# Deepening the attention pipeline: probability exchange in pairs of groups, with the value products and projection several trips behind the scores

A Trainium2 kernel in raw Bass, reviewed for correctness before it was run.

## The reference

~~~python
import numpy as np
import jax
import jax.numpy as jnp
def _softmax(x, axis=-1):
    return jax.nn.softmax(x, axis=axis)
def _gelu(x):
    return jax.nn.gelu(x, approximate=True)
def _silu(x):
    return jax.nn.silu(x)
def _sigmoid(x):
    return jax.nn.sigmoid(x)
def _layernorm(x, axis=-1, eps=1e-05):
    m = jnp.mean(x, axis=axis, keepdims=True)
    v = jnp.var(x, axis=axis, keepdims=True)
    return (x - m) / jnp.sqrt(v + eps)
def _scatter_add(tgt, idx, src, axis=0):
    return tgt.at[idx].add(src)
def _segment_sum(src, seg, n):
    return jax.ops.segment_sum(src, seg, n)
kernel_name = 'mk_prb_d1_jaxref_r8_8e6943'
def setup_inputs(seed: int=0):
    np.random.seed(seed)
    _w = jnp.asarray
    def _L0_attn_setup():
        import jax, jax.numpy as jnp
        import numpy as np
        N_HEADS = 16
        HEAD_DIM = 64
        ROPE_THETA = 10000.0
        def _rope_cos_sin(seq_len, dim, theta):
            inv_freq = 1.0 / theta ** (jnp.arange(0, dim, 2, dtype=jnp.float32) / dim)
            pos = jnp.arange(seq_len, dtype=jnp.float32)
            freqs = pos[:, None] * inv_freq[None, :]
            emb = jnp.concatenate([freqs, freqs], axis=-1)
            return (jnp.cos(emb), jnp.sin(emb))
        def _rotate_half(x):
            d = x.shape[-1] // 2
            return jnp.concatenate([-x[..., d:], x[..., :d]], axis=-1)
        key = jax.random.key(seed)
        ks = jax.random.split(key, 6)
        B, S, D_MODEL, LATENT = (1, 512, 128, 64)
        q_dim = N_HEADS * HEAD_DIM
        sd = lambda fan_in: 1.0 / np.sqrt(fan_in)
        return {'x': jax.random.normal(ks[0], (B, S, D_MODEL), jnp.float32), 'wq': jax.random.normal(ks[1], (q_dim, D_MODEL), jnp.float32) * sd(D_MODEL), 'w_kv_down': jax.random.normal(ks[2], (LATENT, D_MODEL), jnp.float32) * sd(D_MODEL), 'w_k_up': jax.random.normal(ks[3], (q_dim, LATENT), jnp.float32) * sd(LATENT), 'w_v_up': jax.random.normal(ks[4], (q_dim, LATENT), jnp.float32) * sd(LATENT), 'wo': jax.random.normal(ks[5], (D_MODEL, q_dim), jnp.float32) * sd(q_dim)}
    _L0_attn_in = _L0_attn_setup()
    def _L0_ffn_setup():
        import jax, jax.numpy as jnp
        import numpy as np
        TOP_K = 4
        N_GROUP = 4
        TOPK_GROUP = 2
        ROUTED_SCALING = 2.5
        def _route(x, gate_weight):
            scores = jax.nn.sigmoid(x @ gate_weight.T)
            T, E = scores.shape
            gs = E // N_GROUP
            top2, _ = jax.lax.top_k(scores.reshape(T, N_GROUP, gs), 2)
            group_scores = top2.sum(-1)
            _, gidx = jax.lax.top_k(group_scores, TOPK_GROUP)
            gmask = jax.nn.one_hot(gidx, N_GROUP, dtype=jnp.float32).sum(1)
            smask = jnp.repeat(gmask, gs, axis=1) > 0.5
            masked = jnp.where(smask, scores, 0.0)
            topk_idx = jax.lax.top_k(masked, TOP_K)[1]
            topk_w = jnp.take_along_axis(scores, topk_idx, axis=1)
            topk_w = topk_w / (topk_w.sum(-1, keepdims=True) + 1e-20)
            topk_w = topk_w * ROUTED_SCALING
            combine = jnp.zeros((T, E), jnp.float32).at[jnp.arange(T)[:, None], topk_idx].add(topk_w)
            return combine
        key = jax.random.key(seed)
        ks = jax.random.split(key, 6)
        B, S, H = (2, 128, 128)
        E, I, Is = (16, 64, 256)
        g = lambda k, shape, scale: jax.random.normal(k, shape, dtype=jnp.float32) * scale
        return {'hidden_states': g(ks[0], (B, S, H), 1.0), 'gate_weight': g(ks[1], (E, H), 0.02), 'expert_up': g(ks[2], (E, H, I), 0.02), 'expert_down': g(ks[3], (E, I, H), 0.02), 'shared_up': g(ks[4], (H, Is), 0.02), 'shared_down': g(ks[5], (Is, H), 0.02)}
    _L0_ffn_in = _L0_ffn_setup()
    _d = {'L0_attn_x': _L0_attn_in['x'], 'L0_attn_wq': _L0_attn_in['wq'], 'L0_attn_w_kv_down': _L0_attn_in['w_kv_down'], 'L0_attn_w_k_up': _L0_attn_in['w_k_up'], 'L0_attn_w_v_up': _L0_attn_in['w_v_up'], 'L0_attn_wo': _L0_attn_in['wo'], 'L0_ffn_gate_weight': _L0_ffn_in['gate_weight'], 'L0_ffn_expert_up': _L0_ffn_in['expert_up'], 'L0_ffn_expert_down': _L0_ffn_in['expert_down'], 'L0_ffn_shared_up': _L0_ffn_in['shared_up'], 'L0_ffn_shared_down': _L0_ffn_in['shared_down']}
    _x0 = _d['L0_attn_x']
    _d['L0_attn_x'] = jax.random.normal(jax.random.fold_in(jax.random.key(seed), 1), (2, 1024, 128), dtype=_x0.dtype)
    del _x0
    return _d
def reference(L0_attn_x, L0_attn_wq, L0_attn_w_kv_down, L0_attn_w_k_up, L0_attn_w_v_up, L0_attn_wo, L0_ffn_gate_weight, L0_ffn_expert_up, L0_ffn_expert_down, L0_ffn_shared_up, L0_ffn_shared_down):
    def _L0_attn_ref(x, wq, w_kv_down, w_k_up, w_v_up, wo):
        import jax, jax.numpy as jnp
        import numpy as np
        N_HEADS = 16
        HEAD_DIM = 64
        ROPE_THETA = 10000.0
        def _rope_cos_sin(seq_len, dim, theta):
            inv_freq = 1.0 / theta ** (jnp.arange(0, dim, 2, dtype=jnp.float32) / dim)
            pos = jnp.arange(seq_len, dtype=jnp.float32)
            freqs = pos[:, None] * inv_freq[None, :]
            emb = jnp.concatenate([freqs, freqs], axis=-1)
            return (jnp.cos(emb), jnp.sin(emb))
        def _rotate_half(x):
            d = x.shape[-1] // 2
            return jnp.concatenate([-x[..., d:], x[..., :d]], axis=-1)
        B, S, _ = x.shape
        H, D = (N_HEADS, HEAD_DIM)
        q = jnp.einsum('bsd,qd->bsq', x, wq).reshape(B, S, H, D).transpose(0, 2, 1, 3)
        kv_latent = jnp.einsum('bsd,ld->bsl', x, w_kv_down)
        k = jnp.einsum('bsl,ql->bsq', kv_latent, w_k_up).reshape(B, S, H, D).transpose(0, 2, 1, 3)
        v = jnp.einsum('bsl,ql->bsq', kv_latent, w_v_up).reshape(B, S, H, D).transpose(0, 2, 1, 3)
        cos, sin = _rope_cos_sin(S, D, ROPE_THETA)
        cos = cos[None, None]
        sin = sin[None, None]
        q = q * cos + _rotate_half(q) * sin
        k = k * cos + _rotate_half(k) * sin
        scores = jnp.einsum('bhsd,bhtd->bhst', q, k) / jnp.sqrt(jnp.float32(D))
        causal = jnp.triu(jnp.full((S, S), -jnp.inf, dtype=jnp.float32), k=1)
        scores = scores + causal[None, None]
        probs = jax.nn.softmax(scores.astype(jnp.float32), axis=-1).astype(q.dtype)
        out = jnp.einsum('bhst,bhtd->bhsd', probs, v)
        out = out.transpose(0, 2, 1, 3).reshape(B, S, H * D)
        return jnp.einsum('bsq,dq->bsd', out, wo)
    def _L0_ffn_ref(hidden_states, gate_weight, expert_up, expert_down, shared_up, shared_down):
        import jax, jax.numpy as jnp
        import numpy as np
        TOP_K = 4
        N_GROUP = 4
        TOPK_GROUP = 2
        ROUTED_SCALING = 2.5
        def _route(x, gate_weight):
            scores = jax.nn.sigmoid(x @ gate_weight.T)
            T, E = scores.shape
            gs = E // N_GROUP
            top2, _ = jax.lax.top_k(scores.reshape(T, N_GROUP, gs), 2)
            group_scores = top2.sum(-1)
            _, gidx = jax.lax.top_k(group_scores, TOPK_GROUP)
            gmask = jax.nn.one_hot(gidx, N_GROUP, dtype=jnp.float32).sum(1)
            smask = jnp.repeat(gmask, gs, axis=1) > 0.5
            masked = jnp.where(smask, scores, 0.0)
            topk_idx = jax.lax.top_k(masked, TOP_K)[1]
            topk_w = jnp.take_along_axis(scores, topk_idx, axis=1)
            topk_w = topk_w / (topk_w.sum(-1, keepdims=True) + 1e-20)
            topk_w = topk_w * ROUTED_SCALING
            combine = jnp.zeros((T, E), jnp.float32).at[jnp.arange(T)[:, None], topk_idx].add(topk_w)
            return combine
        B, S, H = hidden_states.shape
        x = hidden_states.reshape(-1, H)
        combine = _route(x.astype(jnp.float32), gate_weight)
        up = jnp.einsum('th,ehi->eti', x, expert_up)
        down = jnp.einsum('eti,eih->eth', jax.nn.silu(up), expert_down)
        moe_out = jnp.einsum('te,eth->th', combine, down)
        shared = jax.nn.silu(x @ shared_up) @ shared_down
        return (moe_out + shared).reshape(B, S, H)
    x = L0_attn_x
    xn = _layernorm(x, axis=-1)
    x = x + _L0_attn_ref(xn, L0_attn_wq, L0_attn_w_kv_down, L0_attn_w_k_up, L0_attn_w_v_up, L0_attn_wo) + _L0_ffn_ref(xn, L0_ffn_gate_weight, L0_ffn_expert_up, L0_ffn_expert_down, L0_ffn_shared_up, L0_ffn_shared_down)
    return x
_drawn_inputs = setup_inputs
def setup_inputs(seed=0):
    import zlib
    import numpy as np
    out = dict(_drawn_inputs(seed))
    spreads = {}
    factors = {}
    for name, (base, spread) in spreads.items():
        noise = np.random.default_rng([zlib.crc32(name.encode()), seed]).standard_normal(out[name].shape)
        drawn = base * np.exp(spread * noise) if base else spread * noise
        out[name] = jnp.asarray(drawn.astype(out[name].dtype))
    for name, factor in factors.items():
        out[name] = (out[name] * factor).astype(out[name].dtype)
    return out
~~~

## The kernel before

This version passed the check below.

Parts that the change does not touch are left out, as marked.

~~~python
from contextlib import ExitStack
import numpy as np
import concourse.bass as bass
from concourse import mybir
f32 = mybir.dt.float32
f32r = mybir.dt.float32r
bf16 = mybir.dt.bfloat16
ALU = mybir.AluOpType
ACT = mybir.ActivationFunctionType
AX = mybir.AxisListType
P = 128
B, S, D = 2, 1024, 128
HEADS, HD, LAT = 16, 64, 64
TILES = B * S // P
QB = S // P
QUADS = HEADS // 4
UNITS = B * QUADS
HALF = HD // 2
E, EI, SI = 16, 64, 256
CH = (E * EI + SI) // P
ECH = E * EI // P
GROUPS, TOPG, TOPK = 4, 2, 4
SCALING = 2.5
EPS = 1e-5
TB = 512
LONG, SHORT = [7, 6, 5, 4], [0, 1, 2, 3]
RING = 4
PAIRS = 2
GRPS = 4 * PAIRS * UNITS
FAST = 5
SLOW = 4
def unit_of(k):
    return k // 8
def pair_of(k):
    return k % 8 // 4
def blocks_of(k, r):
    return (LONG if r < 2 else SHORT)[k % 4] + 1
def ring_col(k, r):
    return k % RING * 4 + r
QW = S // 4
PIECES = 8
EARLY = 4
def pieces_at(k):
    if k == -1:
        return [8, 9, 10]
    if 0 <= k and k + 11 < PIECES * UNITS:
        return [k + 11]
    return []
def quarter(e):
    return slice(e % 4 * QW, e % 4 * QW + QW)
def rope_bank(e):
    return 6 + e % 2 if e < PIECES else 7
PAD = E // 2
BLOCKS = B * S // TB
PASSES, PASS_CH, DOWN_LAG = B * S // (2 * TB), 2 * ECH, 2
STACK = 16 * 4
READS = 16 * 4
def block_kernel(nc, x, wq, w_down, w_kup, w_vup, wo, gate, e_up, e_down, s_up, s_down,
                 c_rope, c_ident, c_mask, c_sel, c_lower, out):
    ctx = ExitStack()
    with ctx:
        def sb(name, shape, dt, into=ctx):
            return into.enter_context(nc.sbuf_tensor(name, shape, dt))
        def sem(name):
            return ctx.enter_context(nc.semaphore(name))
# ... lines 66 to 68 left out
        lT = sb("lT", [P, B * S], f32r)
        wqT = sb("wqT", [P, 2 * QUADS, P], f32)
        wkT = sb("wkT", [P, 2 * QUADS, 2, P], f32r)
        lat = sb("lat", [P, TILES, LAT], f32)
        mix = sb("mix", [P, HEADS // 2, P], f32)
# ... lines 74 to 76 left out
        prod = sb("prod", [P, 2, 2, 2, QW], f32)
        negmax = sb("negmax", [P, 4 * RING], f32)
        den = sb("den", [P, 4 * RING], f32)
        rden = sb("rden", [P, 4 * RING], f32)
        roped0 = sb("roped0", [P, 2, 2, S], f32)
        qk = [sb(f"qk{p}", [P, 2, S], f32) for p in range(PAIRS)]
        early = ExitStack()
        with early:
# ... lines 85 to 93 left out
            prefix = sb("prefix", [P, 2, TILES, PAD + E], f32, early)
            wq_raw = sb("wq_raw", [P, 2 * QUADS, D], f32, early)
            wk_raw = sb("wk_raw", [P, 2 * QUADS, 2, LAT], f32, early)
            wv_raw = sb("wv_raw", [P, HEADS // 2, LAT], f32, early)
            wo_raw = sb("wo_raw", [P, HEADS // 2, P], f32, early)
            woT = sb("woT", [P, HEADS // 2, P], f32, early)
            comb3 = sb("comb3", [P, TILES, P], bf16, early)
            sel_raw = sb("sel_raw", [P, ECH * P], f32, early)
            lower = sb("lower", [P, E, E], f32, early)
            mask_raw = sb("mask_raw", [P, P], f32, early)
            gate_raw = sb("gate_raw", [E, D], f32, early)
            tokenT = sb("tokenT", [P, LAT + E], f32, early)
            wd_raw = sb("wd_raw", [P, D], f32, early)
            wdT = sb("wdT", [P, P], f32, early)
            stats = sb("stats", [P, TILES, 6], f32, early)
            mv = sb("mv", [P, TILES, 2], f32, early)
            std = sb("std", [P, 4, TILES], f32, early)
            route = sb("route", [P, 8, TILES * E], f32, early)
        roped = [roped0, sb("roped1", [P, 2, 2, S], f32)]
        prob_l = [[sb(f"prob_l{s}{a}", [P, S], f32) for a in range(2)] for s in range(2)]
        prob_s = [[sb(f"prob_s{s}{a}", [P, TB], f32) for a in range(2)] for s in range(2)]
        zig = [sb(f"zig{s}", [P, 4, 2, FAST, 32], f32) for s in range(2)]
        fastT = [sb(f"fastT{s}", [P, 4, 2, FAST, 32], f32) for s in range(2)]
        slowT = [sb(f"slowT{s}", [P, 2, SLOW, P], f32) for s in range(2)]
        oT = [sb(f"oT{s}", [P, 2 * P], f32) for s in range(2)]
        scaled = [sb(f"scaled{s}", [P, 2, 2, P], f32) for s in range(2)]
        scratch = [nc.dram_tensor(f"scratch{s}", (P, 4, 2 * FAST * 32), f32, kind="Internal").ap() for s in range(2)]
        ps = ctx.enter_context(nc.psum_tensor("ps", [P, 8, TB], f32))
        def long_ps(a):
            return ps[:, 2 * a:2 * a + 2, :].rearrange("p a n -> p (a n)")
        def row_ps(k, r):
            width = blocks_of(k, r) * P
            return long_ps(r)[:, 0:width] if r < 2 else ps[:, r - 2, 0:width]
        def row_sb(k, r):
            return (prob_l if r < 2 else prob_s)[k % 2][r % 2][:, 0:blocks_of(k, r) * P]
        def slow_blocks(k):
            return [(0, kb) for kb in range(FAST, blocks_of(k, 0))] + [(2, kb) for kb in range(blocks_of(k, 2))]
        def halves(bank, t):
            return ps[:, bank, :].rearrange("p (g h t j) -> p t g h j", g=2, h=4, t=2)[:, t]
        def quad_rows(weights, t):
            return weights.rearrange("p (g t) (h j) -> p t g h j", t=2, h=4)[:, t]
        in_ident, in_consts, in_small, in_wq, in_wk, in_wv, in_rope, in_exp = map(
# ... lines 136 to 143 left out
        long_done, short_done, max_done, exp_done, rden_done = map(
            sem, "long_done short_done max_done exp_done rden_done".split())
        slow_pe, slow_act, zig_done, pv_done, o_done, proj_pe, scaled_done, ad_done = map(
            sem, "slow_pe slow_act zig_done pv_done o_done proj_pe scaled_done ad_done".split())
        rope_pe, rope_dve, rot_done, stored = map(sem, "rope_pe rope_dve rot_done stored".split())
        in_zig = [sem("in_zig0"), sem("in_zig1")]
        in_fast = [sem("in_fast0"), sem("in_fast1")]
        in_qk = [sem("in_qk0"), sem("in_qk1")]
        block = ctx.enter_context(nc.Block())
        @block.sync
        def _(sp):
            x_tiles = x.rearrange("b (i p) d -> p (b i) d", p=P)
            for half in range(2):
                tiles = slice(QB * half, QB * half + QB)
                sp.dma_start(acc[:, tiles, :], x_tiles[:, tiles, :]).then_inc(in_x[half], 16)
            sp.dma_start(wk_raw[:, :, 0, :], w_kup.rearrange("(c p) l -> p c l", p=P)).then_inc(in_wk, 16)
            sp.dma_start(lower[:], c_lower).then_inc(in_consts, 16)
            sp.dma_start(mask_raw[:], c_mask).then_inc(in_consts, 16)
            sp.dma_start(sel_raw[:], c_sel).then_inc(in_consts, 16)
            sp.dma_start(down[:, 0:ECH, :], e_down.rearrange("(c f) i h -> (f i) c h", f=2)).then_inc(in_exp, 16)
            sp.dma_start(down[:, ECH:, :], s_down.rearrange("(c p) h -> p c h", p=P)).then_inc(in_exp, 16)
            sp.dma_start(up[:, E * EI:], s_up).then_inc(in_exp, 16)
            sp.dma_start(up[:, 0:E * EI].rearrange("p (e i) -> p e i", i=EI),
                         e_up.rearrange("e h i -> h e i")).then_inc(in_exp, 16)
            sp.dma_start(rope[:], c_rope).then_inc(in_rope, 16)
            def stack(n, p):
                for a in range(2):
                    for t in range(2):
                        head, at = 2 * p + a, HD * a + HALF * t
                        sp.dma_start(qk[p][at:at + HALF, :, :],
                                     roped[n % 2][HALF * head:HALF * head + HALF, :, t, :]).then_inc(in_qk[p], 16)
            def exchange(k):
                s = k % 2
                sp.wait_ge(zig_done, 2 * k + 2)
                if k >= 2:
                    sp.wait_ge(in_fast[s], READS * (k // 2))
                sp.dma_start(scratch[s], zig[s][:].rearrange("p c a b n -> p c (a b n)")).then_inc(in_zig[s], 16)
                sp.wait_ge(in_zig[s], 16 * (k // 2 + 1))
                if k >= 2:
                    sp.wait_ge(pv_done, k - 1)
                by_query = scratch[s].rearrange("(q k) c n -> k q c n", q=4)
                for ki in range(4):
                    sp.dma_start(fastT[s][32 * ki:32 * ki + 32].rearrange("p c a b n -> p c (a b n)"),
                                 by_query[:, :, ki, :]).then_inc(in_fast[s], 16)
            sp.wait_ge(rot_done, PIECES)
            for p in range(PAIRS):
                stack(0, p)
            out_tiles = out.rearrange("b (i p) d -> p (b i) d", p=P)
            for k in range(-1, GRPS - 1):
                n = unit_of(k + 3)
                if (k + 3) % 8 == 0 and 1 <= n < UNITS:
                    sp.wait_ge(rot_done, PIECES * (n + 1))
                    stack(n, 0)
                n = unit_of(k + 1)
                if (k + 1) % 8 == 0 and 1 <= n < UNITS:
                    sp.wait_ge(short_done, 2 * 8 * n)
                    stack(n, 1)
                if k == GRPS // 2 + 3:
                    sp.wait_ge(ad_done, GRPS)
                    sp.dma_start(out_tiles[:, 0:QB, :], acc[:, 0:QB, :]).then_inc(stored, 16)
                exchange(k + 1)
            sp.wait_ge(ad_done, 2 * GRPS)
            sp.dma_start(out_tiles[:, QB:, :], acc[:, QB:, :]).then_inc(stored, 16)
            sp.wait_ge(stored, 32)
        @block.tensor
        def _(pe):
            def done(ins):
                ins.then_inc(first_pe, 1)
            pe.wait_ge(in_ident, 16)
            pe.wait_ge(in_small, 16 * 3)
            nc.tensor.transpose(ps[:, 0, 0:P], wd_raw[:], ident[:])
            done(nc.tensor.transpose(ps[:, 0, P:P + E], gate_raw[:], ident[0:E, 0:E]))
            pe.wait_ge(in_wq, 16)
            for half in range(2):
                for c in range(4):
                    last = nc.tensor.transpose(ps[:, 1 + half, c * P:(c + 1) * P], wq_raw[:, 4 * half + c, :], ident[:])
# ... lines 220 to 301 left out
            for w in range(PASSES):
                for k in range(PASS_CH + DOWN_LAG):
# ... lines 304 to 314 left out
                    if k < EARLY:
                        e = EARLY * w + k
                        if e >= 2:
                            pe.wait_ge(rope_dve, e - 1)
                        rotary(e)
                    d = k - DOWN_LAG
                    if d >= 0:
# ... lines 322 to 325 left out
                        for i in range(TB // P):
                            last = nc.tensor.matmul(ps[:, 4 + d // ECH, i * P:(i + 1) * P],
                                                    hid[:, c, i * P:(i + 1) * P], down[:, c, :],
                                                    start=(c == 0 and i == 0), stop=(c == ECH - 1 and i == TB // P - 1))
                        last.then_inc(down_pe, 1)
            def scores(k, r, chunk):
                p, width = pair_of(k), blocks_of(k, r) * P
                rows = slice(width - P, width)
                lo, hi = chunk * TB, min(chunk * TB + TB, width)
                ended = hi == width
                for a in range(2):
                    half = slice(HD * a, HD * a + HD)
                    to = long_ps(a)[:, lo:hi] if r == 0 else ps[:, a, lo:hi]
                    mm = nc.tensor.matmul(to, qk[p][half, 0, rows], qk[p][half, 1, lo:hi], start=True, stop=True)
                    if ended:
                        mm.then_inc(long_done if r == 0 else short_done, 1)
            def long_scores(k):
                if k:
                    pe.wait_ge(max_done, 4 * k)
                if k % 4 == 0:
                    pe.wait_ge(in_qk[pair_of(k)], STACK * (unit_of(k) + 1))
                for chunk in range(2):
                    scores(k, 0, chunk)
            def short_scores(k):
                pe.wait_ge(max_done, 4 * k + 2)
                scores(k, 2, 0)
            def turn_slow(k):
                pe.wait_ge(exp_done, 4 * k + 4)
                if k:
                    pe.wait_ge(slow_act, 2 * k)
                else:
                    pe.wait_ge(added, 2 * BLOCKS)
                for a in range(2):
                    for n, (r, kb) in enumerate(slow_blocks(k)):
                        last = nc.tensor.transpose(ps[:, 4 + a, n * P:(n + 1) * P],
                                                   row_sb(k, r + a)[:, kb * P:(kb + 1) * P], ident[:])
                    last.then_inc(slow_pe, 1)
            def products(k):
                s, first = k % 2, QB * (unit_of(k) // QUADS)
                pe.wait_ge(slow_act, 2 * k + 2)
                pe.wait_ge(in_fast[s], READS * (k // 2 + 1))
                if k:
                    pe.wait_ge(scaled_done, 4 * k)
                turned = [(0, kb, None) for kb in range(FAST)] + [(r, kb, n) for n, (r, kb) in enumerate(slow_blocks(k))]
                for at, (r, kb, n) in enumerate(turned):
                    for a in range(2):
                        to = ps[HD * a:HD * a + HD, 6, (r // 2) * P:(r // 2 + 1) * P]
                        probs = fastT[s][:, :, a, kb, :] if n is None else slowT[s][:, a, n, :]
                        last = nc.tensor.matmul(to, lat[:, first + kb, :], probs, start=(at == 0),
                                                stop=(at == len(turned) - 1))
                last.then_inc(pv_done, 1)
            def project(k):
                m0 = unit_of(k) % QUADS * 2 + pair_of(k)
                pe.wait_ge(o_done, k + 1)
                pe.wait_ge(rope_dve, min(k + 13, PIECES * UNITS))
                for c in range(2):
                    for a in range(2):
                        half = slice(HD * a, HD * a + HD)
                        last = nc.tensor.matmul(ps[:, 7 - a, c * P:(c + 1) * P],
                                                oT[k % 2][half, c * P:(c + 1) * P], mix[half, m0, :],
                                                start=True, stop=True)
                        if c == 1:
                            last.then_inc(proj_pe, 1)
            for k in range(-1, GRPS + 2):
                if k + 1 < GRPS:
                    long_scores(k + 1)
                if k >= 2:
                    project(k - 2)
                if 0 <= k < GRPS:
                    turn_slow(k)
                if k + 1 < GRPS:
                    short_scores(k + 1)
                if 1 <= k <= GRPS:
                    products(k - 1)
                for e in pieces_at(k):
                    if k >= 2:
                        pe.wait_ge(scaled_done, 4 * (k - 2) + 2)
                    pe.wait_ge(rope_dve, e)
                    rotary(e)
        @block.scalar
        def _(act):
            def copy(dst, src, scale=1.0):
                return nc.scalar.activation(dst, src, ACT.Copy, scale=scale)
            def copied(ins):
                ins.then_inc(first_act, 1)
            def bank4(bank):
                return ps[:, bank, :].rearrange("p (c n) -> p c n", c=4)
            act.dma_start(ident[:], c_ident).then_inc(in_ident, 16)
            for half in range(2):
                act.dma_start(wd_raw[LAT * half:LAT * half + LAT, :], w_down).then_inc(in_small, 16)
            act.dma_start(gate_raw[:], gate).then_inc(in_small, 16)
            act.dma_start(wq_raw[:], wq.rearrange("(c p) d -> p c d", p=P)).then_inc(in_wq, 16)
            act.dma_start(wo_raw[:].rearrange("p c r -> p (c r)"), wo).then_inc(in_wv, 16)
            act.dma_start(wv_raw[:], w_vup.rearrange("(c p) l -> p c l", p=P)).then_inc(in_wv, 16)
            act.wait_ge(ln_var, 1)
            nc.scalar.activation(std[:, 1, :], std[:, 0, :], ACT.Sqrt).then_inc(ln_std, 1)
            act.wait_ge(first_pe, 1)
            copy(wdT[:], ps[:, 0, 0:P])
            copy(tokenT[:, 0:LAT], ps[:, 0, 0:LAT])
            copied(copy(tokenT[:, LAT:], ps[:, 0, P:P + E]))
            for half in range(2):
                act.wait_ge(first_pe, 2 + half)
                for t in range(2):
                    last = copy(quad_rows(wqT[:, 4 * half:4 * half + 4, :], t), halves(1 + half, t), HD ** -0.5)
                copied(last)
            for half in range(2):
                act.wait_ge(first_pe, 4 + half)
                for t in range(2):
                    last = copy(quad_rows(wkT[:, 4 * half:4 * half + 4, 0, :], t), halves(3 + half, t))
                copied(last)
            for b, bank in enumerate((7, 0, 1, 2)):
                act.wait_ge(first_pe, 6 + b)
                copied(copy(xT[:, b * TB:(b + 1) * TB], ps[:, bank, :]))
            by_token = ps[:, 3:7, 0:4 * (LAT + E)].rearrange("p b (i n) -> p b i n", i=4)
            act.wait_ge(first_pe, 10)
            copied(nc.scalar.activation(route[:, 0, :].rearrange("p (b i e) -> p b i e", b=4, i=4),
                                        by_token[:, :, :, LAT:], ACT.Exp, scale=-1.0))
            copied(copy(lat[:].rearrange("p (b i) l -> p b i l", i=4), by_token[:, :, :, 0:LAT]))
            for c, bank in enumerate((7, 0, 1, 2)):
                act.wait_ge(first_pe, 11 + c)
                copied(copy(lT[:, c * TB:(c + 1) * TB], ps[:, bank, :]))
            for half in range(2):
                act.wait_ge(first_pe, 15 + half)
                copied(copy(woT[:, 4 * half:4 * half + 4, :], bank4(5 + half)))
            for half in range(2):
                act.wait_ge(first_pe, 17 + half)
                copied(copy(mix[:, 4 * half:4 * half + 4, :], bank4(3 + half)))
            for b in range(BLOCKS + 1):
                for c in range(CH - ECH):
                    if b == BLOCKS:
                        break
                    act.wait_ge(shared_up, 2 * b + c + 1)
                    if b >= 2:
                        act.wait_ge(shared_down, b - 1)
                    nc.scalar.activation(hid_shared[:, b % 2, c, :], ps[:, 5 + c, :], ACT.Silu).then_inc(shared_act, 1)
                if b == BLOCKS:
                    act.wait_ge(combT_pe, 1)
                    for half in range(2):
                        last = copy(cT[:, half * S:(half + 1) * S], ps[:, 5 + half, :].bitcast(bf16))
                    last.then_inc(combT_done, 1)
                if b:
                    act.wait_ge(shared_down, b)
                    copy(shared_out[:, 4 * b - 4:4 * b, :], bank4(3 + (b - 1) % 2)).then_inc(shared_out_done, 1)
            for w in range(PASSES):
                for k in range(PASS_CH):
                    act.wait_ge(up_pe, w * PASS_CH + k + 1)
                    if w * PASS_CH + k >= ECH:
                        act.wait_ge(down_pe, w * PASS_CH + k - ECH + 1)
                    nc.scalar.activation(hid[:, k % ECH, :], ps[:, k % 2, :], ACT.Silu).then_inc(silu_act, 1)
            def copy_output(k):
                act.wait_ge(pv_done, k + 1)
                if k >= 2:
                    act.wait_ge(proj_pe, 2 * (k - 1))
                copy(oT[k % 2][:], ps[:, 6, 0:2 * P]).then_inc(o_done, 1)
            def scale_rows(k):
                act.wait_ge(rden_done, k + 1)
                if k >= 2:
                    act.wait_ge(ad_done, 2 * (k - 1))
                for a in range(2):
                    act.wait_ge(proj_pe, 2 * k + a + 1)
                    for c in range(2):
                        col = ring_col(k, 2 * c + a)
                        copy(scaled[k % 2][:, a, 1 - c, :], ps[:, 7 - a, c * P:(c + 1) * P],
                             rden[:, col:col + 1]).then_inc(scaled_done, 1)
            def softmax_exp(k, r):
                col = ring_col(k, r)
                act.wait_ge(max_done, 4 * k + r + 1)
                row = row_sb(k, r)
                nc.scalar.activation(row, row, ACT.Exp, bias=negmax[:, col:col + 1], scale=-1.0,
                                     accum_out=den[:, col:col + 1]).then_inc(exp_done, 1)
            def copy_slow(k, a):
                act.wait_ge(slow_pe, 2 * k + a + 1)
                if k >= 2:
                    act.wait_ge(pv_done, k - 1)
                copy(slowT[k % 2][:, a], ps[:, 4 + a, :].rearrange("p (c n) -> p c n", c=SLOW)).then_inc(slow_act, 1)
            for k in range(-1, GRPS + 2):
                if k >= 2:
                    copy_output(k - 2)
                    scale_rows(k - 2)
                if k + 1 < GRPS:
                    softmax_exp(k + 1, 0)
                    softmax_exp(k + 1, 1)
                if 0 <= k < GRPS:
                    copy_slow(k, 0)
                    copy_slow(k, 1)
                if k + 1 < GRPS:
                    softmax_exp(k + 1, 2)
                    softmax_exp(k + 1, 3)
        @block.vector
        def _(dve):
            own = [0]
            def then(ins):
                own[0] += 1
                ins.then_inc(dve_own, 1)
                dve.wait_ge(dve_own, own[0])
            for i in range(TILES):
                if i % QB == 0:
                    dve.wait_ge(in_x[i // QB], 16)
                last = nc.vector.bn_stats(stats[:, i, :], acc[:, i, :])
            then(last)
            for i in range(TILES):
                last = nc.vector.bn_aggr(mv[:, i, :], stats[:, i, :])
            then(last)
            nc.vector.tensor_scalar(std[:, 0, :], mv[:, :, 1], EPS, None, ALU.add).then_inc(ln_var, 1)
            dve.wait_ge(ln_std, 1)
            then(nc.vector.reciprocal(std[:, 2, :], std[:, 1, :]))
            then(nc.vector.tensor_tensor(std[:, 3, :], std[:, 0, :], std[:, 2, :], ALU.mult))
            then(nc.vector.tensor_tensor(std[:, 2, :], std[:, 1, :], std[:, 3, :], ALU.add))
            then(nc.vector.tensor_scalar(std[:, 3, :], std[:, 2, :], 0.5, None, ALU.mult))
            then(nc.vector.reciprocal(std[:, 0, :], std[:, 3, :]))
            for i in range(TILES):
                nc.vector.tensor_scalar(xn[:, i, :], acc[:, i, :], mv[:, i, 0:1], std[:, 0, i:i + 1],
                                        ALU.subtract, ALU.mult).then_inc(ln_done, 1)
            for half in range(2):
                dve.wait_ge(first_act, 4 + half)
                for t in range(2):
                    hi = quad_rows(wkT[:, 4 * half:4 * half + 4, 0, :].bitcast(f32), t)
# ... lines 543 to 545 left out
            def turn(e):
                if e >= 2:
                    dve.wait_ge(rot_done, e - 1)
                dve.wait_ge(rope_pe, e + 1)
                halves_ = ps[:, rope_bank(e), :].rearrange("p (t n) -> p t n", t=2)
                nc.vector.tensor_tensor(prod[:, e % 2], halves_.unsqueeze(2).broadcast_to([P, 2, 2, QW]),
                                        rope[:, :, quarter(e)].unsqueeze(1).broadcast_to([P, 2, 2, QW]),
                                        ALU.mult).then_inc(rope_dve, 1)
            dve.wait_ge(first_act, 10)
            G = TILES * GROUPS
            r_ = [route[:, n, :] for n in range(8)]
            then(nc.vector.tensor_scalar(r_[1], r_[0], 1.0, None, ALU.add))
            then(nc.vector.reciprocal(r_[2], r_[1]))
            four = r_[2].rearrange("p (g a b) -> p g a b", a=2, b=2)
            big, small = r_[3][:, 0:2 * G], r_[3][:, 2 * G:4 * G]
            nc.vector.tensor_tensor(big.rearrange("p (g a) -> p g a", a=2), four[:, :, :, 0], four[:, :, :, 1], ALU.max)
            then(nc.vector.tensor_tensor(small.rearrange("p (g a) -> p g a", a=2), four[:, :, :, 0], four[:, :, :, 1],
                                         ALU.min))
            b2, s2 = big.rearrange("p (g a) -> p g a", a=2), small.rearrange("p (g a) -> p g a", a=2)
            first, a1, a2, second = (r_[4][:, n * G:(n + 1) * G] for n in range(4))
# ... lines 566 to 581 left out
            cmp4 = [r_[n].rearrange("p (t a b) -> p t a b", a=GROUPS, b=GROUPS) for n in (6, 7)]
            dve.wait_ge(in_consts, 16 * 3)
            ranks(gsum, GROUPS, cmp4[0], cmp4[1], lower4, grank)
            then(nc.vector.tensor_scalar(gmask, grank, float(TOPG), None, ALU.is_lt))
# ... lines 586 to 593 left out
            fourth = top8[:, :, TOPK - 1:TOPK].broadcast_to([P, TILES, E])
            dve.wait_ge(zeroed, 1)
            nc.vector.tensor_tensor(by_tile[3], by_tile[1], fourth, ALU.is_gt)
            then(nc.vector.tensor_tensor(prefix[:, 0, :, PAD:], by_tile[1], fourth, ALU.is_equal))
# ... lines 598 to 614 left out
            then(nc.vector.tensor_tensor(r_[7].rearrange("p (t e) -> p t e", e=E), chosen,
                                         r_[6][:, 0:TILES].unsqueeze(2).broadcast_to([P, TILES, E]), ALU.mult))
            then(nc.vector.tensor_scalar(r_[0], r_[7], SCALING, None, ALU.mult))
            rest = r_[0]
            for part in range(3):
                to = comb3[:, :, 32 * part:32 * part + E]
                left = rest.rearrange("p (t e) -> p t e", e=E)
                if part == 2:
                    nc.vector.tensor_copy(to, left).then_inc(comb_done, 1)
                else:
                    then(nc.vector.tensor_copy(to, left))
                    nxt = r_[1 + part]
                    then(nc.vector.tensor_tensor(nxt.rearrange("p (t e) -> p t e", e=E), left, to, ALU.subtract))
                    rest = nxt
            def add_down(w, block_):
                dve.wait_ge(added, BLOCKS)
                dve.wait_ge(down_pe, w * PASS_CH + (block_ + 1) * ECH)
                rows = acc[:, bass.ds(w * (2 * TB // P) + block_ * (TB // P), TB // P), :]
                nc.vector.tensor_tensor(rows, rows, ps[:, 4 + block_, :].rearrange("p (c n) -> p c n", c=4),
                                        ALU.add).then_inc(added, 1)
            for c, bank in enumerate((7, 0, 1, 2)):
                dve.wait_ge(first_act, 12 + c)
                rows, cols = slice(LAT, 2 * LAT), slice(c * TB, (c + 1) * TB)
                nc.vector.tensor_tensor(lT[rows, cols], ps[rows, bank, :], lT[rows, cols].bitcast(f32),
                                        ALU.subtract).then_inc(first_dve, 1)
            dve.wait_ge(in_rope, 16)
            for w in range(PASSES):
                for k in range(PASS_CH):
                    dve.wait_ge(silu_act, w * PASS_CH + k + 1)
                    nc.vector.tensor_tensor(hid[:, k % ECH, :], hid[:, k % ECH, :], ps[:, 2 + k % 2, :],
                                            ALU.mult).then_inc(gated, 1)
# ... lines 646 to 650 left out
            def row_max(k, r):
                col, width = ring_col(k, r), blocks_of(k, r) * P
                if r < 2:
                    dve.wait_ge(long_done, 2 * k + r + 1)
                else:
                    dve.wait_ge(short_done, 2 * k + r - 1)
                if k >= 2:
                    dve.wait_ge(slow_pe, 2 * (k - 1))
                nc.vector.tensor_tensor_reduce(row_sb(k, r), row_ps(k, r), mask[:, S - width:], -1.0, 3e38,
                                               ALU.add, ALU.min,
                                               accum_out=negmax[:, col:col + 1]).then_inc(max_done, 1)
            def reciprocals(k):
                cols = slice(ring_col(k, 0), ring_col(k, 0) + 4)
                dve.wait_ge(exp_done, 4 * k + 4)
                nc.vector.reciprocal(rden[:, cols], den[:, cols]).then_inc(rden_done, 1)
            def turn_fast(k, a):
                dve.wait_ge(exp_done, 4 * k + a + 1)
                if k >= 2:
                    dve.wait_ge(in_zig[k % 2], 16 * (k // 2))
                nc.vector.transpose(zig[k % 2][:, :, a].rearrange("p c b n -> p b c n"),
                                    row_sb(k, a)[:, 0:FAST * P].rearrange("p (b c n) -> p b c n", b=FAST, c=4))\
                    .then_inc(zig_done, 1)
            for k in range(-1, GRPS + 2):
                if k >= 0:
                    for e in pieces_at(k - 1):
                        turn(e)
                if k + 1 < GRPS:
                    row_max(k + 1, 0)
                    row_max(k + 1, 1)
                if 0 <= k < GRPS:
                    reciprocals(k)
                if k + 1 < GRPS:
                    row_max(k + 1, 2)
                    row_max(k + 1, 3)
                    turn_fast(k + 1, 0)
                    turn_fast(k + 1, 1)
        @block.gpsimd
        def _(pool):
            pool.wait_ge(in_wk, 16)
            nc.gpsimd.tensor_copy(wk_raw[:, :, 1, :], wk_raw[:, :, 0, :]).then_inc(wk_twice, 1)
            nc.gpsimd.memset(comb3[:], 0.0)
            nc.gpsimd.memset(prefix[:, :, :, 0:PAD], 0.0).then_inc(zeroed, 1)
            pool.wait_ge(in_ident, 16)
            nc.gpsimd.tensor_copy(identb[:], ident[:]).then_inc(consts_cast, 1)
            pool.wait_ge(in_consts, 16 * 3)
            nc.gpsimd.memset(mask[:, 0:S - P], 0.0)
            nc.gpsimd.tensor_copy(mask[:, S - P:], mask_raw[:]).then_inc(consts_cast, 1)
            nc.gpsimd.tensor_copy(sel[:].rearrange("p c n -> p (c n)"), sel_raw[:]).then_inc(consts_cast, 1)
            for b in range(BLOCKS):
                pool.wait_ge(shared_out_done, b + 1)
                rows = acc[:, 4 * b:4 * b + 4, :]
                nc.gpsimd.tensor_tensor(rows, rows, shared_out[:, 4 * b:4 * b + 4, :], ALU.add).then_inc(added, 1)
            def rotate(e):
                n, z = e // PIECES, e % PIECES
                pool.wait_ge(rope_dve, e + 1)
                if n >= 2 and z == 0:
                    for p in range(PAIRS):
                        pool.wait_ge(in_qk[p], STACK * (n - 1))
                x1, x2 = prod[:, e % 2, 0], prod[:, e % 2, 1]
                to = roped[n % 2][:, z // 4, :, quarter(e)]
                nc.gpsimd.tensor_tensor(to[:, 0, :], x1[:, 0, :], x2[:, 1, :], ALU.subtract)
                nc.gpsimd.tensor_tensor(to[:, 1, :], x2[:, 0, :], x1[:, 1, :], ALU.add).then_inc(rot_done, 1)
            def add_head(k, a):
                lower_i, gap = SHORT[k % 4], LONG[k % 4] - SHORT[k % 4]
                rows = acc[:, bass.ds(unit_of(k) // QUADS * QB + lower_i, 2, step=gap), :]
                if 2 * k + a:
                    pool.wait_ge(ad_done, 2 * k + a)
                pool.wait_ge(scaled_done, 4 * k + 2 * a + 2)
                nc.gpsimd.tensor_tensor(rows, rows, scaled[k % 2][:, a], ALU.add).then_inc(ad_done, 1)
            for e in range(PIECES):
                rotate(e)
            pool.wait_ge(added, 2 * BLOCKS)
            for k in range(-1, GRPS + 2):
                if k >= 0:
                    for e in pieces_at(k - 1):
                        rotate(e)
                if k >= 2:
                    add_head(k - 2, 0)
                    add_head(k - 2, 1)
def kernel(L0_attn_x, L0_attn_wq, L0_attn_w_kv_down, L0_attn_w_k_up, L0_attn_w_v_up, L0_attn_wo,
           L0_ffn_gate_weight, L0_ffn_expert_up, L0_ffn_expert_down, L0_ffn_shared_up, L0_ffn_shared_down):
    import concourse.bacc as bacc
    from concourse.bass_utils import run_bass_kernel_spmd
    inv_freq = (np.float32(1.0) / np.float32(10000.0) ** (np.arange(0, HD, 2, dtype=np.float32) / np.float32(HD)))
    angle = (np.arange(S, dtype=np.float32)[None, :] * inv_freq[:, None]).astype(np.float32)
    rope = np.stack([np.cos(angle), np.sin(angle)], 1).astype(np.float32)
    rope = np.ascontiguousarray(np.tile(rope, (4, 1, 1)))
    sel = np.zeros((P, ECH, P), np.float32)
    for part in range(3):
        for e in range(E):
            sel[32 * part + e, e // 2, EI * (e % 2):EI * (e % 2) + EI] = 1.0
    lower = np.ascontiguousarray(np.broadcast_to(np.tril(np.ones((E, E), np.float32), -1), (P, E, E)))
    arrays = {
        "x": L0_attn_x, "wq": L0_attn_wq, "w_down": L0_attn_w_kv_down, "w_kup": L0_attn_w_k_up,
# ... lines 745 to 752 left out
    for name in list(arrays):
        a = np.ascontiguousarray(arrays[name])
        arrays[name] = a
        args.append(nc.dram_tensor(name, a.shape, mybir.dt.from_np(a.dtype), kind="ExternalInput").ap())
    args.append(nc.dram_tensor("out", (B, S, D), f32, kind="ExternalOutput").ap())
# ... lines 758 to 761 left out
~~~

## The change

The change lengthens the software pipeline of the attention phase so that the DRAM round trip turning the fast probability blocks has several trips in which to finish. Two consecutive groups now share one `zig`/`scratch`/`fastT` slot and one exchange, which halves the number of exchanges and doubles their size. The value products run `LAG = 4` trips after their `turn_slow`, and projection, scaling and accumulation run one trip later still. The statistics ring grows to 8 and `slowT` to four buffers, and each engine's loop is changed to suit.

~~~diff
--- before.py
+++ after.py
@@ -23,9 +23,10 @@
 SCALING = 2.5
 EPS = 1e-5
 TB = 512
 LONG, SHORT = [7, 6, 5, 4], [0, 1, 2, 3]
-RING = 4
+RING = 8
+LAG = 4
 PAIRS = 2
 GRPS = 4 * PAIRS * UNITS
 FAST = 5
 SLOW = 4
@@ -111,14 +112,14 @@
             route = sb("route", [P, 8, TILES * E], f32, early)
         roped = [roped0, sb("roped1", [P, 2, 2, S], f32)]
         prob_l = [[sb(f"prob_l{s}{a}", [P, S], f32) for a in range(2)] for s in range(2)]
         prob_s = [[sb(f"prob_s{s}{a}", [P, TB], f32) for a in range(2)] for s in range(2)]
-        zig = [sb(f"zig{s}", [P, 4, 2, FAST, 32], f32) for s in range(2)]
-        fastT = [sb(f"fastT{s}", [P, 4, 2, FAST, 32], f32) for s in range(2)]
-        slowT = [sb(f"slowT{s}", [P, 2, SLOW, P], f32) for s in range(2)]
+        zig = [sb(f"zig{s}", [P, 4, 2, 2, FAST, 32], f32) for s in range(2)]
+        fastT = [sb(f"fastT{s}", [P, 4, 2, 2, FAST, 32], f32) for s in range(2)]
+        slowT = [sb(f"slowT{s}", [P, 2, SLOW, P], f32) for s in range(4)]
         oT = [sb(f"oT{s}", [P, 2 * P], f32) for s in range(2)]
         scaled = [sb(f"scaled{s}", [P, 2, 2, P], f32) for s in range(2)]
-        scratch = [nc.dram_tensor(f"scratch{s}", (P, 4, 2 * FAST * 32), f32, kind="Internal").ap() for s in range(2)]
+        scratch = [nc.dram_tensor(f"scratch{s}", (P, 4, 4 * FAST * 32), f32, kind="Internal").ap() for s in range(2)]
         ps = ctx.enter_context(nc.psum_tensor("ps", [P, 8, TB], f32))
         def long_ps(a):
             return ps[:, 2 * a:2 * a + 2, :].rearrange("p a n -> p (a n)")
         def row_ps(k, r):
@@ -171,38 +172,39 @@
                     for t in range(2):
                         head, at = 2 * p + a, HD * a + HALF * t
                         sp.dma_start(qk[p][at:at + HALF, :, :],
                                      roped[n % 2][HALF * head:HALF * head + HALF, :, t, :]).then_inc(in_qk[p], 16)
-            def exchange(k):
-                s = k % 2
-                sp.wait_ge(zig_done, 2 * k + 2)
-                if k >= 2:
-                    sp.wait_ge(in_fast[s], READS * (k // 2))
-                sp.dma_start(scratch[s], zig[s][:].rearrange("p c a b n -> p c (a b n)")).then_inc(in_zig[s], 16)
-                sp.wait_ge(in_zig[s], 16 * (k // 2 + 1))
-                if k >= 2:
-                    sp.wait_ge(pv_done, k - 1)
+            def exchange(j):
+                s = j % 2
+                sp.wait_ge(zig_done, 4 * j + 4)
+                if j >= 2:
+                    sp.wait_ge(in_fast[s], READS * (j // 2))
+                sp.dma_start(scratch[s], zig[s][:].rearrange("p c g a b n -> p c (g a b n)")).then_inc(in_zig[s], 16)
+                sp.wait_ge(in_zig[s], 16 * (j // 2 + 1))
+                if j >= 2:
+                    sp.wait_ge(pv_done, 2 * (j - 1))
                 by_query = scratch[s].rearrange("(q k) c n -> k q c n", q=4)
                 for ki in range(4):
-                    sp.dma_start(fastT[s][32 * ki:32 * ki + 32].rearrange("p c a b n -> p c (a b n)"),
+                    sp.dma_start(fastT[s][32 * ki:32 * ki + 32].rearrange("p c g a b n -> p c (g a b n)"),
                                  by_query[:, :, ki, :]).then_inc(in_fast[s], 16)
             sp.wait_ge(rot_done, PIECES)
             for p in range(PAIRS):
                 stack(0, p)
             out_tiles = out.rearrange("b (i p) d -> p (b i) d", p=P)
-            for k in range(-1, GRPS - 1):
+            for k in range(-1, GRPS):
                 n = unit_of(k + 3)
                 if (k + 3) % 8 == 0 and 1 <= n < UNITS:
                     sp.wait_ge(rot_done, PIECES * (n + 1))
                     stack(n, 0)
                 n = unit_of(k + 1)
                 if (k + 1) % 8 == 0 and 1 <= n < UNITS:
                     sp.wait_ge(short_done, 2 * 8 * n)
                     stack(n, 1)
-                if k == GRPS // 2 + 3:
+                if k >= 0 and k % 2:
+                    exchange(k // 2)
+                if k == GRPS // 2 + LAG + 3:
                     sp.wait_ge(ad_done, GRPS)
                     sp.dma_start(out_tiles[:, 0:QB, :], acc[:, 0:QB, :]).then_inc(stored, 16)
-                exchange(k + 1)
             sp.wait_ge(ad_done, 2 * GRPS)
             sp.dma_start(out_tiles[:, QB:, :], acc[:, QB:, :]).then_inc(stored, 16)
             sp.wait_ge(stored, 32)
         @block.tensor
@@ -360,47 +362,47 @@
                         last = nc.tensor.transpose(ps[:, 4 + a, n * P:(n + 1) * P],
                                                    row_sb(k, r + a)[:, kb * P:(kb + 1) * P], ident[:])
                     last.then_inc(slow_pe, 1)
             def products(k):
-                s, first = k % 2, QB * (unit_of(k) // QUADS)
+                s, first = k // 2 % 2, QB * (unit_of(k) // QUADS)
                 pe.wait_ge(slow_act, 2 * k + 2)
-                pe.wait_ge(in_fast[s], READS * (k // 2 + 1))
+                pe.wait_ge(in_fast[s], READS * (k // 4 + 1))
                 if k:
                     pe.wait_ge(scaled_done, 4 * k)
                 turned = [(0, kb, None) for kb in range(FAST)] + [(r, kb, n) for n, (r, kb) in enumerate(slow_blocks(k))]
                 for at, (r, kb, n) in enumerate(turned):
                     for a in range(2):
                         to = ps[HD * a:HD * a + HD, 6, (r // 2) * P:(r // 2 + 1) * P]
-                        probs = fastT[s][:, :, a, kb, :] if n is None else slowT[s][:, a, n, :]
+                        probs = fastT[s][:, :, k % 2, a, kb, :] if n is None else slowT[k % 4][:, a, n, :]
                         last = nc.tensor.matmul(to, lat[:, first + kb, :], probs, start=(at == 0),
                                                 stop=(at == len(turned) - 1))
                 last.then_inc(pv_done, 1)
             def project(k):
                 m0 = unit_of(k) % QUADS * 2 + pair_of(k)
                 pe.wait_ge(o_done, k + 1)
-                pe.wait_ge(rope_dve, min(k + 13, PIECES * UNITS))
+                pe.wait_ge(rope_dve, min(k + LAG + 12, PIECES * UNITS))
                 for c in range(2):
                     for a in range(2):
                         half = slice(HD * a, HD * a + HD)
                         last = nc.tensor.matmul(ps[:, 7 - a, c * P:(c + 1) * P],
                                                 oT[k % 2][half, c * P:(c + 1) * P], mix[half, m0, :],
                                                 start=True, stop=True)
                         if c == 1:
                             last.then_inc(proj_pe, 1)
-            for k in range(-1, GRPS + 2):
+            for k in range(-1, GRPS + LAG + 1):
                 if k + 1 < GRPS:
                     long_scores(k + 1)
-                if k >= 2:
-                    project(k - 2)
+                if k >= LAG + 1:
+                    project(k - LAG - 1)
+                if LAG <= k < GRPS + LAG:
+                    products(k - LAG)
+                if k + 1 < GRPS:
+                    short_scores(k + 1)
                 if 0 <= k < GRPS:
                     turn_slow(k)
-                if k + 1 < GRPS:
-                    short_scores(k + 1)
-                if 1 <= k <= GRPS:
-                    products(k - 1)
                 for e in pieces_at(k):
-                    if k >= 2:
-                        pe.wait_ge(scaled_done, 4 * (k - 2) + 2)
+                    if k >= LAG + 1:
+                        pe.wait_ge(scaled_done, 4 * (k - LAG - 1) + 2)
                     pe.wait_ge(rope_dve, e)
                     rotary(e)
         @block.scalar
         def _(act):
@@ -494,24 +496,25 @@
                 nc.scalar.activation(row, row, ACT.Exp, bias=negmax[:, col:col + 1], scale=-1.0,
                                      accum_out=den[:, col:col + 1]).then_inc(exp_done, 1)
             def copy_slow(k, a):
                 act.wait_ge(slow_pe, 2 * k + a + 1)
-                if k >= 2:
-                    act.wait_ge(pv_done, k - 1)
-                copy(slowT[k % 2][:, a], ps[:, 4 + a, :].rearrange("p (c n) -> p c n", c=SLOW)).then_inc(slow_act, 1)
-            for k in range(-1, GRPS + 2):
-                if k >= 2:
-                    copy_output(k - 2)
-                    scale_rows(k - 2)
+                if k >= 4:
+                    act.wait_ge(pv_done, k - 3)
+                copy(slowT[k % 4][:, a], ps[:, 4 + a, :].rearrange("p (c n) -> p c n", c=SLOW)).then_inc(slow_act, 1)
+            for k in range(-1, GRPS + LAG + 1):
+                if k >= LAG + 1:
+                    scale_rows(k - LAG - 1)
                 if k + 1 < GRPS:
                     softmax_exp(k + 1, 0)
                     softmax_exp(k + 1, 1)
+                if LAG <= k < GRPS + LAG:
+                    copy_output(k - LAG)
+                if k + 1 < GRPS:
+                    softmax_exp(k + 1, 2)
+                    softmax_exp(k + 1, 3)
                 if 0 <= k < GRPS:
                     copy_slow(k, 0)
                     copy_slow(k, 1)
-                if k + 1 < GRPS:
-                    softmax_exp(k + 1, 2)
-                    softmax_exp(k + 1, 3)
         @block.vector
         def _(dve):
             own = [0]
             def then(ins):
@@ -664,27 +667,28 @@
                 dve.wait_ge(exp_done, 4 * k + 4)
                 nc.vector.reciprocal(rden[:, cols], den[:, cols]).then_inc(rden_done, 1)
             def turn_fast(k, a):
                 dve.wait_ge(exp_done, 4 * k + a + 1)
-                if k >= 2:
-                    dve.wait_ge(in_zig[k % 2], 16 * (k // 2))
-                nc.vector.transpose(zig[k % 2][:, :, a].rearrange("p c b n -> p b c n"),
+                if k >= 4:
+                    dve.wait_ge(in_zig[k // 2 % 2], 16 * (k // 4))
+                nc.vector.transpose(zig[k // 2 % 2][:, :, k % 2, a].rearrange("p c b n -> p b c n"),
                                     row_sb(k, a)[:, 0:FAST * P].rearrange("p (b c n) -> p b c n", b=FAST, c=4))\
                     .then_inc(zig_done, 1)
-            for k in range(-1, GRPS + 2):
+            for k in range(-1, GRPS):
                 if k >= 0:
                     for e in pieces_at(k - 1):
                         turn(e)
                 if k + 1 < GRPS:
                     row_max(k + 1, 0)
                     row_max(k + 1, 1)
-                if 0 <= k < GRPS:
-                    reciprocals(k)
+                if k >= 0:
+                    turn_fast(k, 0)
+                    turn_fast(k, 1)
                 if k + 1 < GRPS:
                     row_max(k + 1, 2)
                     row_max(k + 1, 3)
-                    turn_fast(k + 1, 0)
-                    turn_fast(k + 1, 1)
+                if k >= 0:
+                    reciprocals(k)
         @block.gpsimd
         def _(pool):
             pool.wait_ge(in_wk, 16)
             nc.gpsimd.tensor_copy(wk_raw[:, :, 1, :], wk_raw[:, :, 0, :]).then_inc(wk_twice, 1)
@@ -719,15 +723,15 @@
                 nc.gpsimd.tensor_tensor(rows, rows, scaled[k % 2][:, a], ALU.add).then_inc(ad_done, 1)
             for e in range(PIECES):
                 rotate(e)
             pool.wait_ge(added, 2 * BLOCKS)
-            for k in range(-1, GRPS + 2):
+            for k in range(-1, GRPS + LAG + 1):
                 if k >= 0:
                     for e in pieces_at(k - 1):
                         rotate(e)
-                if k >= 2:
-                    add_head(k - 2, 0)
-                    add_head(k - 2, 1)
+                if k >= LAG + 1:
+                    add_head(k - LAG - 1, 0)
+                    add_head(k - LAG - 1, 1)
 def kernel(L0_attn_x, L0_attn_wq, L0_attn_w_kv_down, L0_attn_w_k_up, L0_attn_w_v_up, L0_attn_wo,
            L0_ffn_gate_weight, L0_ffn_expert_up, L0_ffn_expert_down, L0_ffn_shared_up, L0_ffn_shared_down):
     import concourse.bacc as bacc
     from concourse.bass_utils import run_bass_kernel_spmd
~~~

## The check

The check is the build for the chip, then a run in the instruction-level simulator with its race detector on. The run must end, and the outputs must be finite and agree with the reference within bounds. The ways it can end:

A. it passes
B. a data race: two accesses to the same memory (SBUF, PSUM or DRAM) that nothing orders, a PSUM bank conflict among them
C. a semaphore race: a wait that different increments can meet, or an increment or clear that is not ordered with a wait and can change what the wait sees
D. deadlock or hang: instructions wait on each other for ever, whether the build finds the cycle, the simulator stops, or the run times out
E. NaN or inf turns up in an output or on the way
F. wrong values: finite, but they differ from the reference by more than the check allows
G. a read of memory that was never written or still holds another tile's data, or an access out of bounds
H. the build refuses the kernel: no space, an operand or instruction that the hardware rules do not allow, or a check of the builder such as low-precision accumulation
I. the chip stops the program with an error

## The review, before the run

**Exchange path.** This has the most new arithmetic. `exchange(j)` covers groups 2j and 2j+1 and runs in SP trip 2j+1, so j goes 0..31.
- `zig_done >= 4*j+4` is exactly the end of `turn_fast(2j+1)`.
- `turn_fast(k)` refills `zig[k//2%2]` after `in_zig >= 16*(k//4)`. That is the value after exchange `k//2-2`, the last reader of the slot.
- `scratch[s]` is rewritten after `in_fast[s] >= 64*(j//2)`, which means all four reads of exchange j-2 have landed.
- `fastT[s]` is rewritten after `pv_done >= 2*(j-1)`, so products up to 2j-3 are done. Exchange j-2 held groups 2j-4 and 2j-3.
- `products(k)` waits for `READS*(k//4+1)`. For k=63 that is 1024, reached by exchange 31.
- Layout: `(q k) c n -> k q c n` carries 640 elements per row on both sides, and `fastT[s][:, :, k % 2, a, kb, :]` is [128, 4, 32]. Both `g` halves are written before the copy, so no NaN is read.

**Ring and other buffers.**
- `slowT[k%4]`: `pv_done >= k-3` means `products(k-4)` is done.
- `rden`: `scale_rows(k)` is in ACT trip k+5. `reciprocals(k+8)` waits for exps that ACT issues in trip k+7, so eight slots are enough.
- `den` and `negmax` are ordered through `max_done`, `slow_pe` and DVE order.
- `prob_*`: `row_max(k)` waits for `slow_pe >= 2*(k-1)`. `turn_fast(k-2)` precedes `row_max(k-1, 3)` on DVE, and `long_scores(k)` waits for that `max_done` before it raises the `long_done` that `row_max(k)` waits for.
- `oT` and `scaled` keep their two slots with `proj_pe >= 2*(k-1)` and `ad_done >= 2*(k-1)`.

**PSUM.**
- Bank 6: `products(k)` → `copy_output(k)` → `project(k)` through `o_done` → `scale_rows(k)` → `products(k+1)` through `scaled_done >= 4*(k+1)`. This holds although project and products are now adjacent on PE.
- Bank 7: the last rotary before `project(k-5)` is e=k+10, issued in trip k-1. The wait is `(k-5)+LAG+12 = k+11`, so `turn(k+10)` has read the bank. The next rotary waits for `4*(k-5)+2`, both bank-7 copies.
- Banks 0–3: `max_done >= 4k` guards long scores and `4k+2` guards short scores.
- Banks 4/5: `slow_act >= 2*k`. Four slow blocks always fill the bank.

**Cycles.** In PE trip k:
- Long scores need DVE trip k-1.
- `project(k-5)` needs `copy_output` from ACT trip k-1 and the first step of DVE trip k.
- `products(k-4)` needs `scale_rows(k-5)`, which opens ACT trip k and depends on that project, `reciprocals(k-5)` and Pool trip k-2. It also needs an exchange from SP trip k-3 or earlier, and that waits for products of PE trip k-3 at the latest.
- `turn_slow(k)` moved behind short scores. `row_max(k+1)` only asks for `turn_slow(k-1)`.
- SP `stack(n,0)` in trip 8n-3 needs piece 8n+7, rotated in Pool trip 8n-3.
- The half store at SP trip 39 needs `add_head(31)`, Pool trip 36.

No edge points forward.

**Tails.** PE, ACT and Pool run to trip 68, giving `project(63)`, `scale_rows(63)` and `add_head(63)`. DVE stops at 63 after `reciprocals(63)`, and its last piece is in trip 53.

**Overlay.** Larger `zig`, `fastT` and `slowT` move over other early tensors, such as `wq_raw`, `comb3` and `route`. Their first writers follow `exp_done`, `zig_done` or `slow_pe`. DVE has by then joined PE through `long_done`, ACT through `exp_done` and Pool through `added`, so those readers are finished.

**Space, the place of least trust.** The post-early tensors grow by 28 KiB to 104,448 bytes. The visible persistent tensors come to about 70,000. `acc`, `xT`, `rope`, `mask` and `ident` add about 27,000 by inference, since those lines are hidden. The total is near 202,000 against about 212,992 usable (the Trainium skill, "SBUF — State Buffer"). One more 8 KiB tensor would still fit.

**Numerics** are unchanged.

A 86%, B 4%, C 1%, D 3%, E 0.5%, F 1.5%, G 0.5%, H 3%, I 0.5%.

Forecast: A

## The result

The version passed the check. It also gave the right result on a Trainium2 chip.

## Which parts matter

Each of these was run through the same check:

- the change without its part at lines 175 to 204 (from `def exchange(k):`) of the kernel before: was refused by the build ("ValueError: Input dims and shape must have the same length. input_dims = [["p"], ["c"], ["a"], ["b"], ["n"]], input_shape = [128, 4, 2, 2, 5, 32] /   line 761, in kernel: block_kernel(nc, *args) /   line 154, in block_kernel: @block.sync")
- the change without its part at lines 364 to 380 (from `s, first = k % 2, QB * (unit_of(k) // QUADS)`) of the kernel before: was refused by the build ("AssertionError: matmul output free dimension mismatch: expected 640 (rhs free dimension), but got 128 /   line 762, in kernel: block_kernel(nc, *args) /   line 210, in block_kernel: @block.tensor")
- the change without its part at lines 389 to 508 (from `for k in range(-1, GRPS + 2):`) of the kernel before: read memory that it had not written, or went out of bounds ("RuntimeError: Attempt to read data for sbuf tensor den (id: 19) accessed memory that's partially uninitialized")

## Why

The version passes because each reuse of a buffer still waits for its last reader, through more copies, a changed wait or an old wait that still covers it, and no wait points to a trip that cannot be reached. The three runs with a part left out show that some parts belong together. None of them isolates a single wait.

**Paired exchange.** `exchange(j)` starts after `zig_done >= 4 * j + 4`, which is the end of `turn_fast(2j+1)`. `zig` is refilled only after `in_zig[k // 2 % 2]` reaches `16 * (k // 4)`. `scratch` is rewritten only after all four reads of exchange j-2 have landed, by `in_fast[s] >= READS * (j // 2)`. `fastT` is rewritten only after `pv_done >= 2 * (j - 1)`. The `in_zig` and `in_fast` thresholds are full DMA counts, and the page "DMA: Bandwidth & Descriptors" of the Trainium skill says that only the full count proves the data has landed.

Two runs show how the extra group axis ties the code together. With the old SP part, the five-name pattern met a six-dimensional `zig` and the build refused it. With the old `products`, the index `[:, :, a, kb, :]` left 4 × 5 × 32 = 640 columns where 128 were wanted, and the build refused that too. Both are shape errors and say nothing about ordering.

**Ring.** `scale_rows(k)` now runs in ACT trip k+5. With `RING = 8`, its `rden` slot is rewritten by `reciprocals(k+8)`, which needs exps from ACT trip k+7. With `RING = 4`, `reciprocals(k+4)` would need only exps from trip k+3, so nothing would order the write after the read (not run).

**Slow blocks.** `slowT[k % 4]` with `pv_done >= k - 3` waits for `products(k-4)`, the last reader of that buffer.

**Bank 7.** While pieces remain, the newest rotary before `project(k-5)` is e = k+10, issued in trip k-1. The wait is (k-5) + `LAG` + 12 = k+11, exactly its `turn`. One more would ask for a rotary that PE issues only later in the same trip, and PE would stall (not run).

**Bank 6.** The chain `products`, `copy_output`, `project`, `scale_rows`, next `products` is closed by `pv_done`, `o_done`, `proj_pe` and `scaled_done >= 4 * k`.

**Engine order.** In PE trip k, `products(k-4)` needs `scale_rows(k-5)`, which opens ACT trip k. It also needs an exchange from SP trip k-3 or earlier.

The third run, without lines 389 to 508, stopped on a partly unwritten `den`. By the line numbers of the hunks, that range ends before the removal of the old trailing `softmax_exp(k + 1, 2)` and `(k + 1, 3)`. The likely reading is therefore that rows 2 and 3 lost their exps altogether. `exp_done` would then reach 4 through rows 0 and 1 of groups 0 and 1. `reciprocals(0)` would pass its wait and read four `den` columns with two unwritten. This is inferred from the ranges; the message names only `den`. On that reading, `exp_done >= 4 * k + 4` counts increments and relies on ACT issuing four per group in order.

**Not settled.** No run shows the smallest safe `RING`, `LAG` or `slowT` count, or the DVE and Pool loop changes taken alone. The exact SBUF total, and some early readers whose memory the larger buffers reuse, lie in lines left out above. That the build accepted the kernel and the race detector stayed silent is the evidence there. No timing is shown.

## On a chip

The simulator leaves real DMA and engine timing open, such as the DRAM round trip through `scratch`, which the code guards with full completion counts. Here a Trainium2 run also gave the right result. Nothing shown says how often it was run or whether it became faster.

## The review in hindsight

The forecast was right. What decided it was working the waits out as trip numbers: "The wait is `(k-5)+LAG+12 = k+11`, so `turn(k+10)` has read the bank", and the walk through PE trip k that ended in "No edge points forward".

The ring check was also sound: it compared ACT trip k+5 with trip k+7 instead of trusting that a larger ring suffices.

The place of least trust, SBUF space, rested on an estimate for tensors whose lines were hidden. The review marked it as inference, and the build accepted the kernel.

One thing was left implicit. The review named `exp_done` in its overlay check and leaned on the exps in its ring check without saying that the `exp_done` thresholds hold only because ACT issues exactly four exps per group, in order. The run without lines 389 to 508, as read above, broke that assumption. In the version under review the assumption holds, so the forecast did not suffer.

## What to carry to other kernels

When a consumer is moved several trips later, recompute for each buffer the trip of its last read and the trip that the next writer's wait really proves; then size the ring from those numbers. When a buffer gains an axis, change every rearrange and index over it together, as the two refused builds show. When instructions that raise a counting semaphore are moved between places in a loop, recount the increments per trip: a threshold says how many have fired, not which ones. For DMA, wait for the full completion count, which is the sum over all of them where several DMAs in flight that nothing orders share a semaphore; the Trainium skill's page "DMA: Bandwidth & Descriptors" says that only the full count proves the data has landed.
